# A change to a kernel

A Trainium2 kernel in raw Bass. Each change is traced through the code before it is run; then its result is given, and at the end why.

## The inputs

From the reference program:

~~~python
kernel_name = 'mk_xattn_ffn_d1_seqx_r4_d5b3d6'
~~~

The reference program's inputs, by name, type and shape:

~~~text
x: float32 [4, 512, 256]
ctx_1024: float32 [4, 512, 256]
L0_xattn_wq: float32 [256, 256]
L0_xattn_wk: float32 [256, 256]
L0_xattn_wv: float32 [256, 256]
L0_xattn_wo: float32 [256, 256]
L0_ffn_w1: float32 [4, 256, 1024]
L0_ffn_b1: float32 [4, 1024]
L0_ffn_w2: float32 [4, 1024, 256]
L0_ffn_b2: float32 [4, 256]
L0_ffn_wr: float32 [256, 4]
L0_ffn_br: float32 [4]
~~~

## The kernel

This version passes the check below. Parts that the changes do not touch are left out, as marked.

~~~python
import concourse.bass as bass
from concourse import mybir
from contextlib import ExitStack
F32 = mybir.dt.float32
F32R = mybir.dt.float32r
I32 = mybir.dt.int32
U32 = mybir.dt.uint32
ACT = mybir.ActivationFunctionType
ALU = mybir.AluOpType
X = mybir.AxisListType.X
P = 128
B, L, D = 4, 512, 256
NI = L // P
DC = D // P
# ... lines 15 to 17 left out
H, E = 1024, 4
HC = H // P
EPS = 1e-5
N = B * L
TS = 256
NS = TS // P
NT = (2 * N + E * (TS - 1)) // TS
# ... lines 25 to 27 left out
ROW = D + 1 + E
NOBODY = 2 * N
COLS = {}
# ... lines 31 to 34 left out
    COLS[_name] = (_at, _at + _n)
    _at += _n
NCONST = _at
def xattn_ffn_kernel(nc, x, ctx_in, wq, wk, wv, wo, w1, b1, w2, b2, wr, br, consts, out):
    with ExitStack() as stack:
        at = [16512]
        def place(name, shape, dt=F32):
            n = 4
            for s in shape[1:]:
                n *= s
            t = nc.alloc_sbuf_tensor_at(name, shape, dt, offset=at[0])
            at[0] += (n + 31) // 32 * 32
            return t
        def sem(name):
            return stack.enter_context(nc.semaphore(name))
        rows = nc.dram_tensor("rows_by_expert", (ROWS, ROW), F32)
        out_rows = out.rearrange("b t d -> (b t) d")
        ct = place("constants", [P, NCONST])
        def const(name, rows_=P):
            a, z = COLS[name]
            return ct[0:rows_, a:z]
        w1raw = place("w1raw", [P, E, DC, H])
        w2hi = place("w2hi", [P, E, HC, D], F32R)
        w2lo = place("w2lo", [P, E, HC, D], F32R)
        b1t = place("b1t", [P, E, HC])
        table = place("tile_table", [1, 2, NT], I32)
        fillrow = place("fill_row", [1, E], I32)
        sofar = place("chosen_so_far", [P, B * NI + 1, E])
        gam = place("gelu_b1", [P, E * HC])
        gamhi = place("gelu_b1_hi", [P, E * HC], F32R)
        gamlo = place("gelu_b1_lo", [P, E * HC], F32R)
# ... lines 66 to 72 left out
        prods = place("products", [P, 2, 4, D])
        fx = place("folded_x", [P, NI, D])
        fc = place("folded_ctx", [P, NI, D])
        fct = place("folding_ctx", [P, 2, D])
# ... lines 77 to 93 stand in the diff
        vare = place("var_eps", [P, NI, 1])
        nmr = place("neg_mean_rstd", [P, NI, 1])
        stats2 = place("stats2", [P, NI, 6])
        mv2 = place("mean_var2", [P, NI, 2])
        rstd2 = place("rstd2", [P, NI, 1])
        vare2 = place("var_eps2", [P, NI, 1])
        nmr2 = place("neg_mean_rstd2", [P, NI, 1])
# ... lines 101 to 134 left out
        at[0] = phases
        w1hi = place("w1hi", [P, 2, DC, H], F32R)
        w1lo = place("w1lo", [P, 2, DC, H], F32R)
        start_hs = at[0]
        hs = place("hidden", [P, HC, TS])
        kb = place("row_shift", [P, E, D])
        xhi = place("xhat_hi", [P, 2, DC, TS], F32R)
        xlo = place("xhat_lo", [P, 2, DC, TS], F32R)
# ... lines 143 to 148 stand in the diff
        hlo = place("hidden_lo", [P, 2, HC, TS], F32R)
        yk = place("y_shifted", [P, NS, D])
        yg = place("y_gated", [P, 2, NS, D])
        end_b = at[0]
        at[0] = start_hs
        b2b = place("b2_all", [P, E, D])
        ck = place("gelu_b1_w2", [P, E, D])
        assert at[0] <= start_hhi
# ... lines 157 to 167 stand in the diff
        s_dfull, s_dfree = sem("bank01_full"), sem("bank01_free")
        s_b1x, s_b1t = sem("b1_transposed"), sem("b1_copied")
        s_mv, s_rstd, s_xn, s_fx, s_fc = [sem(n) for n in ("x_stats", "x_rstd", "x_normed", "x_folded", "ctx_folded")]
        s_kq, s_kev, s_prod, s_cross = [sem(n) for n in ("kq_spectra", "k_copied", "kq_products", "cross_ready")]
        s_inv, s_even, s_corr, s_ntop, s_exp6, s_mix = [sem(n) for n in
            ("inverse_ready", "even_copied", "corr_ready", "neg_max_ready", "exp6_ready", "mix_ready")]
        s_cwo, s_cwoc, s_vwo, s_vwoc, s_mt, s_mtc, s_att, s_x1 = [sem(n) for n in
            ("ctx_wo_ready", "ctx_wo_copied", "value_wo_ready", "value_wo_copied", "mix_transposed", "mix_t_copied",
             "att_ready", "x1_ready")]
        s_mv2, s_rstd2, s_xhat, s_log, s_gap, s_exg = [sem(n) for n in
            ("x1_stats", "x1_rstd", "xhat_ready", "logits_ready", "gap_ready", "exp_gap_ready")]
        s_chosen, s_pre, s_rank, s_route, s_table = [sem(n) for n in
            ("chosen_ready", "prefix_ready", "prefix_read", "route_ready", "table_ready")]
        s_scat = [sem(f"scattered{i}") for i in range(2)]
        s_blank, s_fill, s_x1out = sem("blank_ready"), sem("padding_written"), sem("x1_written")
        s_dve, s_pool = sem("vector_step"), sem("gpsimd_step")
        s_gam, s_gamhi, s_gamlo, s_ck, s_kb = [sem(n) for n in
            ("gelu_b1_ready", "gelu_b1_hi_ready", "gelu_b1_lo_ready", "c_ready", "row_shift_ready")]
        s_xg = [sem(f"tile_in{i}") for i in range(2)]
        s_tr, s_xhi, s_xlo, s_w1hi, s_w1lo = [sem(n) for n in
# ... lines 188 to 199 stand in the diff
        KF = HC // 2
        def in_pairs(eng, tile, first, last):
            pairs = (last + 1 - first) // 2
# ... lines 203 to 210 left out
        def _(sp):
            def load_x(b):
                if b >= 2:
                    sp.wait_ge(s_fx, b - 1)
                sp.dma_start(xn[:, b % 2, :, :], x[b].rearrange("(i p) d -> p i d", p=P)).then_inc(s_xin[b % 2], 16)
            def load_residual(b):
                if b >= 2:
                    sp.wait_ge(s_x1out, 16 * (b - 1))
                    sp.wait_ge(s_xhat, b - 1)
                sp.dma_start(xs[:, b % 2, :, :], x[b].rearrange("(p i) d -> p i d", p=P)).then_inc(s_xres[b % 2], 16)
            def load_ctx(b):
                if b >= 2:
# ... lines 223 to 241 stand in the diff
            sp.dma_start(wr_s[:, :, :], wr.rearrange("(c p) n -> p c n", p=P)).then_inc(s_wr, 16)
# ... lines 243 to 250 stand in the diff
                sp.dma_start(rows[a:a + TS, :].rearrange("(s p) c -> p s c", p=P), blank[:, :, :].broadcast_to((P, NS, ROW))).then_inc(s_fill, 16)
            for b in range(B):
                if b + 2 < B:
                    load_x(b + 2)
                    load_ctx(b + 2)
                sp.wait_ge(s_x1, b + 1)
# ... lines 257 to 265 stand in the diff
            for e in range(E):
                r = sp.value_load(fillrow[0:1, e:e + 1], min_val=e * REGION, max_val=e * REGION + N)
                sp.dma_start(rows[bass.ds(r, TS), :].rearrange("(s p) c -> p s c", p=P), blank[:, :, :].broadcast_to((P, NS, ROW))).then_inc(s_fill, 16)
            sp.wait_ge(s_fill, 16 * (SPARE + E))
            for r in range(2):
                sp.wait_ge(s_scat[r], 16 * 2 * NI * (B // 2))
            def load_tile(t, r, turn, first=False):
# ... lines 273 to 279 stand in the diff
            in_pairs(sp, load_tile, 2, NT - 1)
        @block.gpsimd
        def _(pool):
            n = [0]
            def step(ins):
                ins.then_inc(s_pool, 1)
                n[0] += 1
# ... lines 287 to 298 stand in the diff
                    pool.wait_ge(read, b)
                step(nc.gpsimd.tensor_scalar(v[:, :, :], src[:, :, 1:2], EPS, None, ALU.add))
                step(nc.gpsimd.tensor_tensor(r[:, :, :], v[:, :, :], mhalf[:, :, :], ALU.pow))
                step(nc.gpsimd.tensor_tensor(v[:, :, :], src[:, :, 0:1], r[:, :, :], ALU.mult))
                nc.gpsimd.tensor_scalar(m[:, :, :], v[:, :, :], -1.0, None, ALU.mult).then_inc(done, 1)
            def fold_ctx(b):
                pool.wait_ge(s_cin[b % 2], 16 * (b // 2 + 1))
                if b:
                    pool.wait_ge(s_dfull, use_of["front", b - 1, 1] + 1)
                c = cs[:, b % 2, :, :]
                step(nc.gpsimd.tensor_tensor(fct[:, :, :], c[:, 0:2, :], c[:, 2:4, :], ALU.add))
                nc.gpsimd.tensor_tensor(fc[:, 2:4, :], c[:, 0:2, :], c[:, 2:4, :], ALU.subtract)
                nc.gpsimd.tensor_tensor(fc[:, 0, :], fct[:, 0, :], fct[:, 1, :], ALU.add)
                step(nc.gpsimd.tensor_tensor(fc[:, 1, :], fct[:, 0, :], fct[:, 1, :], ALU.subtract))
                nc.gpsimd.memset(mhalf[:, :, :], -0.5).then_inc(s_fc, 1)
            def cross_spectrum(b):
                for eo in range(2):
                    pool.wait_ge(s_prod, 2 * b + eo + 1)
                    if b:
                        pool.wait_ge(s_inv, 2 * b)
                    pr = prods[:, eo, :, :]
                    if eo == 0:
                        step(nc.gpsimd.tensor_scalar(cross[:, 0, 0, :], pr[:, 1, :], const("NOTDC"), None, ALU.mult))
                        nc.gpsimd.tensor_tensor(cross[:, 0, 0, :], cross[:, 0, 0, :], pr[:, 0, :], ALU.add)
                        step(nc.gpsimd.tensor_tensor(cross[:, 0, 1, :], pr[:, 3, :], pr[:, 2, :], ALU.subtract))
                        nc.gpsimd.tensor_copy(cross[0:1, 0, 1, :], prods[0:1, 0, 1, :]).then_inc(s_cross, 1)
                    else:
                        nc.gpsimd.tensor_tensor(cross[:, 1, 0, :], pr[:, 0, :], pr[:, 1, :], ALU.add)
                        nc.gpsimd.tensor_tensor(cross[:, 1, 1, :], pr[:, 3, :], pr[:, 2, :], ALU.subtract).then_inc(s_cross, 1)
            def scatter(b):
                r = b % 2
                pool.wait_ge(s_route, b + 1)
                pool.wait_ge(s_xhat, b + 1)
                for k in range(2):
                    for i in range(NI):
                        pool.indirect_dma_start(
                            out=rows[:, :], out_offset=bass.IndirectOffsetOnAxis(ap=pos[:, b, k, i:i + 1], axis=0),
                            in_=pay[:, r, i, :], in_offset=None, bounds_check=ROWS - 1,
# ... lines 337 to 365 stand in the diff
                pool.wait_ge(s_w1hi, 2 * t + 2)
                if not first:
                    pool.wait_ge(s_h, HC * (t - 1))
                for c in range(DC):
                    nc.gpsimd.tensor_tensor(w1lo[:, r, c, :], w1raw[:, bass.ds(e, 1), c, :].rearrange("p a h -> p (a h)"),
                                            w1hi[:, r, c, :].bitcast(F32), ALU.subtract).then_inc(s_w1lo, 1)
            def add_rows(t, r, first=False):
                pool.wait_ge(s_meta, 2 * t + 2)
                if not first:
                    pool.wait_ge(s_hold, t)
# ... lines 376 to 381 left out
                nc.gpsimd.tensor_tensor(hold[:, 1:2], hold[:, 0:1], hold[:, 0:1], ALU.add).then_inc(s_hold, 1)
# ... lines 383 to 387 left out
            def tile(t, r, turn, edge=None):
                if edge != "last":
                    split_w1(t + 1, 1 - r, edge == "first")
                if edge != "first":
                    add_rows(t - 1, 1 - r, edge == "second")
# ... lines 393 to 399 stand in the diff
            tile(0, 0, 0, "first")
            tile(1, 1, 0, "second")
            in_pairs(pool, tile, 2, NT - 2)
            tile(NT - 1, (NT - 1) % 2, (NT - 1) // 2, "last")
# ... lines 404 to 406 left out
        def _(act):
            nc_act = nc.scalar.activation
            def normed(b, src, dst, r, m, ready, done):
                act.wait_ge(ready, b + 1)
                for i in range(NI):
                    last = nc_act(dst[:, i, 0:D], src[:, i, :], ACT.Identity, bias=m[:, i, :], scale=r[:, i, :])
                last.then_inc(done, 1)
            def norm_x(b):
                normed(b, xn[:, b % 2, :, :], xn[:, b % 2, :, :], rstd, nmr, s_rstd, s_xn)
# ... lines 416 to 438 stand in the diff
                                  accum_out=sum6[:, 0, c, :])
                last.then_inc(s_exp6, 1)
            def values(b):
# ... lines 442 to 454 stand in the diff
                if b >= 2:
                    act.wait_ge(s_scat[b % 2], 16 * 2 * NI * (b // 2))
                normed(b, xs[:, b % 2, :, :], pay[:, b % 2, :, :], rstd2, nmr2, s_rstd2, s_xhat)
                for k in range(2):
                    from_bank(use_of["xhat", b, k], xt2[:, k, :])
# ... lines 460 to 490 stand in the diff
                nc_act(b1c[:, r, :], b1t[:, bass.ds(e, 1), :].rearrange("p a h -> p (a h)"), ACT.Copy).then_inc(s_b1c, 1)
            def split_x(t, r, first=False):
                act.wait_ge(s_tr, t + 1)
                if not first:
                    act.wait_ge(s_h, HC * (t - 1))
                nc_act(xhi[:, r, :, :], ps[:, XT, :], ACT.Copy).then_inc(s_xhi, 1)
            def gelus(t, r, first=False):
                act.wait_ge(s_b1c, t + 1)
                for h in range(HC):
                    act.wait_ge(s_h, HC * t + 2 * (h // 2) + 2)
                    if not first:
                        act.wait_ge(s_hlo, KF * (t - 1) + h // 2 + 1)
                    nc_act(hs[:, h, :], ps[:, HB + h // 2, (h % 2) * TS:(h % 2 + 1) * TS], ACT.Gelu,
                           bias=b1c[:, r, h:h + 1]).then_inc(s_gelu, 1)
# ... lines 505 to 509 left out
            act.wait_ge(s_x1, B)
# ... lines 511 to 515 left out
            tile(0, 0, 0, "first")
            in_pairs(act, tile, 1, NT - 2)
            tile(NT - 1, (NT - 1) % 2, (NT - 1) // 2, "last")
        @block.vector
        def _(dve):
            v = nc.vector
            n = [0]
            def step(ins):
                ins.then_inc(s_dve, 1)
                n[0] += 1
                dve.wait_ge(s_dve, n[0])
# ... lines 527 to 535 left out
            def stats_x(b):
                dve.wait_ge(s_xin[b % 2], 16 * (b // 2 + 1))
                moments(b, xn[:, b % 2, :, :], stats, mv, s_rstd, s_mv)
            def fold_x(b):
                dve.wait_ge(s_xn, b + 1)
                if b:
                    dve.wait_ge(s_dfull, use_of["front", b - 1, 3] + 1)
                a = xn[:, b % 2, :, :]
                step(v.tensor_tensor(fx[:, 2:4, :], a[:, 0:2, :], a[:, 2:4, :], ALU.subtract))
# ... lines 545 to 550 stand in the diff
                    dve.wait_ge(s_kev, 2 * b + eo + 1)
                    if b:
                        dve.wait_ge(s_cross, 2 * b - 1 + eo)
                    q = ps[:, QEV + 2 * eo, :].rearrange("p (r c) -> p r c", r=2)
                    v.tensor_tensor(prods[:, eo, 0:2, :], q, ks[:, eo, :, :], ALU.mult)
                    v.tensor_tensor(prods[:, eo, 2:4, :], q, ks[:, eo, ::-1, :], ALU.mult).then_inc(s_prod, 1)
# ... lines 557 to 564 stand in the diff
                for c in range(DC):
                    dve.wait_ge(s_corr, 2 * b + c + 1)
# ... lines 567 to 591 left out
            def add_att(b):
# ... lines 593 to 595 left out
                v.tensor_tensor(xb, ps[:, ATT:ATT + 2, :].rearrange("p a n -> p (a n)"), xb, ALU.add).then_inc(s_x1, 1)
                dve.wait_ge(s_x1, b + 1)
                moments(b, xs[:, b % 2, :, :], stats2, mv2, s_rstd2, s_mv2)
            def choose(b):
                dve.wait_ge(s_log, b + 1)
# ... lines 601 to 607 left out
                v.tensor_tensor(gap[:, :], best[:, :, 1], best[:, :, 0], ALU.subtract).then_inc(s_gap, 1)
# ... lines 609 to 621 left out
            def route(b):
                r = b % 2
                dve.wait_ge(s_pre, b + 1)
                v.tensor_tensor(rank[:, :, :], ps[:, LOG, 64:64 + NI * E].rearrange("p (i e) -> p i e", e=E),
                                const("REGION").rearrange("p (i e) -> p i e", e=E), ALU.add).then_inc(s_rank, 1)
                dve.wait_ge(s_rank, b + 1)
# ... lines 628 to 639 left out
                step(v.tensor_tensor(gate[:, :], exg[:, :], den[:, 1, :], ALU.mult))
                v.tensor_tensor(gsplit[:, 0, :, :], onehot[:, 0, :, :], den[:, 1, :].unsqueeze(2).broadcast_to((P, NI, E)), ALU.mult)
# ... lines 642 to 648 stand in the diff
                step(v.tensor_copy(scr[:, 0, :], scri[:, 1, :]))
                tiles, ends, jump = scr[:, 0, :], scr[:, 1, :], scr[:, 2, :]
# ... lines 651 to 657 left out
                step(v.tensor_tensor(gd[:, :, :], ge[:, :, :], jump.unsqueeze(2).broadcast_to((1, E, NT)), ALU.mult))
                step(v.tensor_reduce(tbf[:, 1, :], gd[:, :, :].rearrange("p e t -> p t e"), X, ALU.add))
# ... lines 660 to 688 stand in the diff
            step(v.tensor_tensor(ck[:, :, :].rearrange(flat), ps[:, CB:CB + 2, :].rearrange("p a n -> p (a n)"),
                                 b2b[:, :, :].rearrange(flat), ALU.add))
            v.tensor_tensor(kb[:, :, :], b2b[:, :, :], ck[:, :, :], ALU.subtract)
            step(v.tensor_reduce(csum[:, :], ck[:, :, :].rearrange("p e d -> p d e"), X, ALU.add))
            v.tensor_tensor(kb[:, :, :], kb[:, :, :], csum[:, :].unsqueeze(1).broadcast_to((P, E, D)), ALU.add).then_inc(s_kb, 1)
            def split_x(t, r):
                dve.wait_ge(s_xhi, t + 1)
                v.tensor_tensor(xlo[:, r, :, :].rearrange("p c n -> p (c n)"), ps[:, XT, :],
                                xhi[:, r, :, :].rearrange("p c n -> p (c n)").bitcast(F32), ALU.subtract).then_inc(s_xlo, 1)
            def split_h(t, r, early=False):
                if not early:
                    dve.wait_ge(s_f2, 2 * t - 2)
                for q in range(KF):
                    dve.wait_ge(s_gelu, HC * t + 2 * q + 2)
                    v.tensor_copy(hhi[:, r, 2 * q:2 * q + 2, :], hs[:, 2 * q:2 * q + 2, :]).then_inc(s_hhi, 1)
                    dve.wait_ge(s_hhi, KF * t + q + 1)
                    v.tensor_tensor(hlo[:, r, 2 * q:2 * q + 2, :], hs[:, 2 * q:2 * q + 2, :],
                                    hhi[:, r, 2 * q:2 * q + 2, :].bitcast(F32), ALU.subtract).then_inc(s_hlo, 1)
            def shift_y(t, first=False):
                e = dve.value_load(table[0:1, 0, bass.ds(t, 1)], min_val=0, max_val=E - 1)
                for s in range(NS):
                    dve.wait_ge(s_f2, 2 * t + s + 1)
                    if not first:
# ... lines 712 to 732 stand in the diff
            in_pairs(dve, tile, 2, NT - 2)
            tile(NT - 1, (NT - 1) % 2, (NT - 1) // 2, "last")
            shift_y(NT - 1)
        @block.tensor
        def _(pe):
            mm = nc.tensor.matmul
# ... lines 739 to 743 left out
            def front(b):
                for src, f, ready in ((0, fc, s_fc), (1, fx, s_fx)):
                    pe.wait_ge(ready, b + 1)
                    for c in range(DC):
                        bank = take_bank(use_of["front", b, 2 * src + c])
                        w = slice(c * P, (c + 1) * P)
                        quarters = bank[:, 0:2 * P].rearrange("p (r h n) -> p r h n", r=2, h=2)
                        mm(quarters[:, :, 0, :], f[:, 0, w], const("F_AA"), start=True, stop=True)
                        mm(quarters[:, :, 1, :], f[:, 1, w], const("F_AB"), start=True, stop=True)
                        for k in range(2):
                            last = mm(bank[:, 2 * P:4 * P], f[:, 2 + k, w],
                                      const("F_B")[:, k * D:(k + 1) * D], start=(k == 0), stop=(k == 1))
                        last.then_inc(s_dfull, 1)
            def project(b):
                pe.wait_ge(s_dfree, use_of["front", b, 3] + 1)
                for eo in range(2):
                    for src, w in ((0, wk_s), (1, wq_s)):
                        bk = KEV + 2 * eo + src
                        if b:
                            if src == 1:
                                pe.wait_ge(s_prod, 2 * b - 1 + eo)
                            elif eo == 1:
# ... lines 766 to 775 stand in the diff
                                          spec[:, src, c, (2 * eo + ri) * P:(2 * eo + ri + 1) * P], w[:, c, :],
                                          start=(c == 0), stop=(c == DC - 1))
                        last.then_inc(s_kq, 1)
            def inverse(b):
# ... lines 780 to 785 stand in the diff
                        dst = ps[:, INV + c, eo * TS:(eo + 1) * TS]
                        mm(dst, cross[:, eo, 0, w], const(g0), start=True, stop=False)
                        last = mm(dst, cross[:, eo, 1, w], const(g1), start=False, stop=True)
# ... lines 789 to 796 stand in the diff
                                      cs[:, b % 2, 2 * half + k, c * P:(c + 1) * P], wo_s[:, k, :],
                                      start=(k == 0), stop=(k == 1))
                    last.then_inc(s_cwo, 1)
                for c in range(DC):
                    for d in range(DC):
                        pe.wait_ge(s_cwoc, 2 * b + d + 1)
                        last = mm(ps[:, ATT + c, :], wv_s[:, d, c * P:(c + 1) * P],
                                  cwo[:, d, :, :].rearrange("p a n -> p (a n)"), start=(d == 0), stop=(d == DC - 1))
                    last.then_inc(s_vwo, 1)
# ... lines 806 to 816 left out
            def logits(b):
                pe.wait_ge(s_xhat, b + 1)
                for c in range(DC):
                    bank = take_bank(use_of["xhat", b, c])
                    for i in range(NI):
# ... lines 822 to 828 stand in the diff
                                  start=(c == 0), stop=(c == DC - 1))
                last.then_inc(s_log, 1)
            def prefix(b):
                pe.wait_ge(s_chosen, b + 1)
                dst = ps[:, LOG, 64:64 + NI * E]
                mm(dst, const("TRI"), chosen[:, :, :].rearrange("p i e -> p (i e)"), start=True, stop=False)
# ... lines 835 to 865 stand in the diff
                    j = e * HC + h
                    for k, (g, w) in enumerate(((gamhi, w2hi), (gamhi, w2lo), (gamlo, w2hi))):
                        last = mm(dst, g[:, j:j + 1].broadcast_to((P, P)), w[:, e, h, :],
                                  start=(h == 0 and k == 0), stop=(h == HC - 1 and k == 2))
            last.then_inc(s_ck, 1)
            def transpose_tile(t, r, turn, first=False):
                pe.wait_ge(s_xg[r], 16 * (turn + 1))
# ... lines 873 to 879 left out
            def up(t, r, first=False):
                pe.wait_ge(s_xlo, t + 1)
                pe.wait_ge(s_w1lo, 2 * t + 2)
                for h in range(HC):
                    if not first:
                        pe.wait_ge(s_gelu, HC * (t - 1) + 2 * (h // 2) + 2)
# ... lines 886 to 915 left out
            pe.wait_ge(s_x1, B)
            tile(0, 0, 0, "first")
            pe.wait_ge(s_kb, 1)
            tile(1, 1, 0, "second")
            in_pairs(pe, tile, 2, NT - 2)
            tile(NT - 1, (NT - 1) % 2, (NT - 1) // 2, "last")
# ... lines 922 to 977 left out
~~~

## The check

Each version is built for the chip and then run in the instruction-level simulator with its race detector on. The run must end, and the outputs must be finite and agree with the reference within bounds. A version can fail by a data race, a semaphore race, a deadlock, NaN or inf, wrong values, a read of memory that it has not written, or a refusal by the build. The simulator fills memory that was never written with NaN and refuses most reads of bytes that still belong to an earlier tile.

## Change 1, to the kernel above

~~~diff
--- before.py
+++ after.py
@@ -77,17 +77,17 @@
         cs = place("ctx_ring", [P, 2, NI, D])
         cross = place("cross_spectrum", [P, 2, 2, D])
         cwo = place("ctx_wo", [P, DC, 2, D])
+        xt2 = nc.alloc_sbuf_tensor_at("xhat_t", [P, DC, L], F32, offset=at[0] - DC * L * 4)
         vwo = place("value_wo", [P, DC, 2, D])
         mixt = place("mix_t", [P, DC, P])
         evens = place("even_part", [P, DC, TS])
         corr = place("corr", [P, DC, L])
-        xt2 = nc.alloc_sbuf_tensor_at("xhat_t", [P, DC, L], F32, offset=at[0] - DC * L * 4)
         wv_s = place("wv_s", [P, DC, D])
         wo_s = place("wo_s", [P, DC, D])
         wr_s = place("wr_s", [P, DC, E])
         br_s = place("br_s", [P, E])
         b1rows = place("b1rows", [E * HC, P])
-        w2stage = place("w2_stage", [P, 2, D])
+        w2stage = place("w2_stage", [P, 2, 2, D])
         stats = place("stats", [P, NI, 6])
         mv = place("mean_var", [P, NI, 2])
         rstd = place("rstd", [P, NI, 1])
@@ -143,6 +143,7 @@
         b1c = place("b1_tile", [P, 2, HC])
         idt = place("tokens_tile", [P, 2, NS, 1], I32)
         gt = place("gates_tile", [P, 2, NS, 1])
+        meta = place("rows_meta", [P, 2, NS, ROW - D])
         xg = place("rows_in", [P, 2, NS, ROW])
         start_hhi = at[0]
         hhi = place("hidden_hi", [P, 2, HC, TS], F32R)
@@ -157,11 +158,12 @@
         assert max(end_a, end_b) <= nc.sbuf_usable_end
         ps = stack.enter_context(nc.psum_tensor("banks", [P, 8, L], F32))
         SPEC, KEV, QEV, KOD, INV = 0, 2, 3, 4, 6
-        ATT, LOG, CNT = 4, 2, 2
-        XT, HB, YB, CB = 0, 1, 5, 6
+        ATT, LOG = 4, 7
+        XT, HB, YB, CB = 0, 1, 5, 5
         s_cst, s_wqk, s_wvo, s_wr, s_b1, s_b2, s_w1 = [sem(n) for n in
-            ("const_in", "wq_wk_in", "wv_wo_in", "wr_br_in", "b1_in", "b2_in", "w1_in")]
-        s_w2in, s_w2 = sem("w2_stage_in"), sem("w2_split")
+            ("rest_of_constants_in", "wq_wk_in", "wv_wo_in", "wr_br_in", "b1_in", "b2_in", "w1_in")]
+        s_fwd = sem("forward_transform_in")
+        s_w2in, s_w2hi, s_w2 = [sem(f"w2_stage_in{i}") for i in range(2)], sem("w2_hi_ready"), sem("w2_split")
         s_xin = [sem(f"x_in{i}") for i in range(2)]
         s_xres = [sem(f"residual_in{i}") for i in range(2)]
         s_cin = [sem(f"ctx_in{i}") for i in range(2)]
@@ -188,12 +190,12 @@
             ("tile_transposed", "xhat_hi_ready", "xhat_lo_ready", "w1_hi_ready", "w1_lo_ready")]
         s_b1c, s_h, s_gelu, s_hhi, s_hlo, s_f2 = [sem(n) for n in
             ("b1_tile_ready", "hidden_sums", "gelu_ready", "hidden_hi_ready", "hidden_lo_ready", "expert_out")]
-        s_hold = sem("wait_step_done")
+        s_hold, s_taken = sem("wait_step_done"), sem("meta_taken")
         s_yk, s_yg, s_meta, s_add = [sem(n) for n in ("y_shifted_ready", "y_gated_ready", "meta_ready", "added")]
-        uses = [("front", 0, k) for k in range(4)]
+        uses = [("front", b, k) for b in range(2) for k in range(4)]
         for b in range(B):
-            if b + 1 < B:
-                uses += [("front", b + 1, k) for k in range(4)]
+            if b + 2 < B:
+                uses += [("front", b + 2, k) for k in range(4)]
             uses += [("xhat", b, k) for k in range(2)]
         use_of = {u: n for n, u in enumerate(uses)}
         NUSE = len(uses)
@@ -223,19 +225,15 @@
                     sp.wait_ge(s_fc, b - 1)
                     sp.wait_ge(s_cwo, 2 * (b - 1))
                 sp.dma_start(cs[:, b % 2, :, :], ctx_in[b].rearrange("(i p) d -> p i d", p=P)).then_inc(s_cin[b % 2], 16)
-            def load_w2(k):
-                if k:
-                    sp.wait_ge(s_w2, k)
-                e, h = k // 4, 2 * (k % 4)
-                sp.dma_start(w2stage[:, :, :],
-                             w2[e, h * P:(h + 2) * P, :].rearrange("(h p) d -> p h d", p=P)).then_inc(s_w2in, 16)
+            fwd = COLS["G_RE"][0]
             load_x(0)
-            sp.dma_start(ct[:, :], consts).then_inc(s_cst, 16)
             load_ctx(0)
+            sp.dma_start(ct[:, 0:fwd], consts[:, 0:fwd]).then_inc(s_fwd, 16)
             sp.dma_start(wk_s[:, :, :], wk.rearrange("(c p) n -> p c n", p=P)).then_inc(s_wqk, 16)
             sp.dma_start(wq_s[:, :, :], wq.rearrange("(c p) n -> p c n", p=P)).then_inc(s_wqk, 16)
             load_x(1)
             load_ctx(1)
+            sp.dma_start(ct[:, fwd:NCONST], consts[:, fwd:NCONST]).then_inc(s_cst, 16)
             sp.dma_start(wv_s[:, :, :], wv.rearrange("(c p) n -> p c n", p=P)).then_inc(s_wvo, 16)
             sp.dma_start(wo_s[:, :, :], wo.rearrange("(c p) n -> p c n", p=P)).then_inc(s_wvo, 16)
             sp.dma_start(b1rows[:, :], b1.rearrange("e (h p) -> (e h) p", p=P)).then_inc(s_b1, 16)
@@ -243,8 +241,6 @@
             sp.dma_start(br_s[:, :], br.partition_broadcast(P)).then_inc(s_wr, 16)
             load_residual(0)
             load_residual(1)
-            for k in range(4):
-                load_w2(k)
             sp.wait_ge(s_blank, 2)
             for k in range(SPARE):
                 a = E * REGION + k * TS
@@ -257,9 +253,6 @@
                 sp.dma_start(out[b].rearrange("(p i) d -> p i d", p=P), xs[:, b % 2, :, :]).then_inc(s_x1out, 16)
                 if b + 2 < B:
                     load_residual(b + 2)
-                if b < 3:
-                    for k in range(4 * b + 4, 4 * b + 8):
-                        load_w2(k)
             sp.wait_ge(s_x1, B)
             sp.dma_start(b2b[:, :, :], b2.partition_broadcast(P)).then_inc(s_b2, 16)
             sp.wait_ge(s_table, 1)
@@ -273,7 +266,7 @@
                 a = sp.value_load(table[0:1, 1, bass.ds(t, 1)], min_val=0, max_val=ROWS - TS)
                 if not first:
                     sp.wait_ge(s_tr, t - 1)
-                    sp.wait_ge(s_meta, 2 * t - 2)
+                    sp.wait_ge(s_taken, t - 1)
                 sp.dma_start(xg[:, r, :, :], rows[bass.ds(a, TS), :].rearrange("(s p) c -> p s c", p=P)).then_inc(s_xg[r], 16)
             load_tile(0, 0, 0, True)
             load_tile(1, 1, 0, True)
@@ -287,12 +280,6 @@
                 pool.wait_ge(s_pool, n[0])
             def load_w1(e):
                 pool.dma_start(w1raw[:, e, :, :], w1[e].rearrange("(c p) h -> p c h", p=P)).then_inc(s_w1, 16)
-            def split_w2(k):
-                pool.wait_ge(s_w2in, 16 * (k + 1))
-                e, h = k // 4, 2 * (k % 4)
-                step(nc.gpsimd.tensor_copy(w2hi[:, e, h:h + 2, :], w2stage[:, :, :]))
-                nc.gpsimd.tensor_tensor(w2lo[:, e, h:h + 2, :], w2stage[:, :, :], w2hi[:, e, h:h + 2, :].bitcast(F32),
-                                        ALU.subtract).then_inc(s_w2, 1)
             def rsqrt(b, src, v, r, m, ready, done, read):
                 pool.wait_ge(ready, b + 1)
                 if b:
@@ -337,29 +324,30 @@
                             oob_is_err=True).then_inc(s_scat[r], 16)
             step(nc.gpsimd.memset(mhalf[:, :, :], -0.5))
             step(nc.gpsimd.memset(hold[:, :], 0.0))
-            load_w1(0)
             fold_ctx(0)
             rsqrt(0, mv, vare, rstd, nmr, s_mv, s_rstd, s_xn)
+            load_w1(0)
+            fold_ctx(1)
+            rsqrt(1, mv, vare, rstd, nmr, s_mv, s_rstd, s_xn)
+            load_w1(1)
             step(nc.gpsimd.memset(blank[:, :, :], 0.0))
             nc.gpsimd.memset(blank[:, :, D:D + 1].bitcast(I32), NOBODY).then_inc(s_blank, 1)
             nc.gpsimd.memset(sofar[:, 0, :], 0.0).then_inc(s_blank, 1)
-            fold_ctx(1)
-            rsqrt(1, mv, vare, rstd, nmr, s_mv, s_rstd, s_xn)
-            load_w1(1)
+            pool.wait_ge(s_cst, 16)
             cross_spectrum(0)
             for b in range(B):
-                if b < 2:
+                if b + 1 < B:
+                    cross_spectrum(b + 1)
+                if b + 2 < B:
                     load_w1(b + 2)
-                for k in range(4 * b, 4 * b + 4):
-                    split_w2(k)
-                    if k % 4 == 1:
-                        rsqrt(b, mv2, vare2, rstd2, nmr2, s_mv2, s_rstd2, s_xhat)
-                        if b + 1 < B:
-                            cross_spectrum(b + 1)
-                if b + 2 < B:
                     rsqrt(b + 2, mv, vare, rstd, nmr, s_mv, s_rstd, s_xn)
                     fold_ctx(b + 2)
-                scatter(b)
+                if b == B - 1:
+                    scatter(b - 1)
+                rsqrt(b, mv2, vare2, rstd2, nmr2, s_mv2, s_rstd2, s_xhat)
+                if 0 < b < B - 1:
+                    scatter(b - 1)
+            scatter(B - 1)
             last_token = pool.to_reg(N - 1)
             def split_w1(t, r, first=False):
                 e = pool.value_load(table[0:1, 0, bass.ds(t, 1)], min_val=0, max_val=E - 1)
@@ -393,7 +381,6 @@
             pool.wait_ge(s_x1, B)
             pool.wait_ge(s_table, 1)
             pool.wait_ge(s_w1, 16 * E)
-            split_w1(0, 0, True)
             for q in range(2):
                 pool.wait_ge(s_scat[q], 16 * 2 * NI * (B // 2))
             pool.wait_ge(s_x1out, 16 * B)
@@ -416,23 +403,36 @@
             def from_bank(use, dst):
                 act.wait_ge(s_dfull, use + 1)
                 nc_act(dst, ps[:, SPEC + use % 2, :], ACT.Copy).then_inc(s_dfree, 1)
-            def front(b):
+            def front(b, src):
                 if b:
                     act.wait_ge(s_kq, 4 * b)
-                for k in range(4):
+                for k in (2 * src, 2 * src + 1):
                     from_bank(use_of["front", b, k], spec[:, k // 2, k % 2, :])
+            def load_w2(k):
+                e, h = k // 4, 2 * (k % 4)
+                act.dma_start(w2stage[:, k % 2, :, :],
+                              w2[e, h * P:(h + 2) * P, :].rearrange("(h p) d -> p h d", p=P)).then_inc(s_w2in[k % 2], 16)
+            def split_w2(k):
+                if k + 1 < 4 * E:
+                    if k:
+                        act.wait_ge(s_w2, k)
+                    load_w2(k + 1)
+                act.wait_ge(s_w2in[k % 2], 16 * (k // 2 + 1))
+                e, h = k // 4, 2 * (k % 4)
+                nc_act(w2hi[:, e, h:h + 2, :], w2stage[:, k % 2, :, :], ACT.Copy).then_inc(s_w2hi, 1)
             def copy_k(b):
                 for eo in range(2):
                     act.wait_ge(s_kq, 4 * b + 2 * eo + 1)
                     if b:
                         act.wait_ge(s_prod, 2 * b - 1 + eo)
                     nc_act(ks[:, eo, :, :], ps[:, KEV + 2 * eo, :], ACT.Copy).then_inc(s_kev, 1)
-            def evens_exp(b):
+            def evens_copy(b):
                 for c in range(DC):
                     act.wait_ge(s_inv, 2 * b + c + 1)
                     if b:
                         act.wait_ge(s_corr, 2 * b - 1 + c)
                     nc_act(evens[:, c, :], ps[:, INV + c, 0:TS], ACT.Copy).then_inc(s_even, 1)
+            def exp_top(b):
                 act.wait_ge(s_ntop, b + 1)
                 for c in range(DC):
                     last = nc_act(ex6[:, c, 0:KTOP], top[:, c, 0:KTOP], ACT.Exp, bias=ntop[:, c, :],
@@ -442,13 +442,14 @@
                 for c in range(DC):
                     act.wait_ge(s_cwo, 2 * b + c + 1)
                     if b:
-                        act.wait_ge(s_vwo, 2 * b)
+                        act.wait_ge(s_log, b)
                     nc_act(cwo[:, c, :, :], ps[:, INV + c, :], ACT.Copy).then_inc(s_cwoc, 1)
                 for c in range(DC):
                     act.wait_ge(s_vwo, 2 * b + c + 1)
                     if b:
                         act.wait_ge(s_att, b)
                     nc_act(vwo[:, c, :, :], ps[:, ATT + c, :], ACT.Copy).then_inc(s_vwoc, 1)
+            def copy_mix(b):
                 act.wait_ge(s_mt, b + 1)
                 nc_act(mixt[:, :, :], ps[:, INV, 0:D], ACT.Copy).then_inc(s_mtc, 1)
             def norm_x1(b):
@@ -460,31 +461,55 @@
             def exp_gap(b):
                 act.wait_ge(s_gap, b + 1)
                 nc_act(exg[:, :], gap[:, :], ACT.Exp).then_inc(s_exg, 1)
+            load_w2(0)
             norm_x(0)
+            front(0, 0)
+            front(0, 1)
+            norm_x(1)
+            copy_k(0)
+            front(1, 0)
+            front(1, 1)
             act.wait_ge(s_b1x, 1)
             nc_act(b1t[:, :, :], ps[:, INV + 1, 0:E * HC], ACT.Copy).then_inc(s_b1t, 1)
-            front(0)
-            norm_x(1)
-            copy_k(0)
-            for b in range(B):
-                evens_exp(b)
-                if b + 1 < B:
-                    front(b + 1)
-                values(b)
-                if b + 1 < B:
-                    copy_k(b + 1)
-                norm_x1(b)
-                if b + 2 < B:
-                    norm_x(b + 2)
-                exp_gap(b)
+            act.wait_ge(s_b1t, 1)
             nc_act(gam[:, :], b1t[:, :, :], ACT.Gelu).then_inc(s_gam, 1)
             act.wait_ge(s_gam, 1)
             nc_act(gamhi[:, :], gam[:, :], ACT.Copy).then_inc(s_gamhi, 1)
+            split_w2(0)
+            evens_copy(0)
+            exp_top(0)
+            k = 1
+            for b in range(B):
+                if b + 1 < B:
+                    copy_k(b + 1)
+                    split_w2(k)
+                    k += 1
+                values(b)
+                if b + 2 < B:
+                    norm_x(b + 2)
+                copy_mix(b)
+                if b + 1 < B:
+                    evens_copy(b + 1)
+                if b + 2 < B:
+                    front(b + 2, 0)
+                if b + 1 < B:
+                    exp_top(b + 1)
+                    split_w2(k)
+                    k += 1
+                if b + 2 < B:
+                    front(b + 2, 1)
+                norm_x1(b)
+                for _ in range(3 if b < B - 1 else 0):
+                    split_w2(k)
+                    k += 1
+                exp_gap(b)
+            assert k == 4 * E
             def split_w1(t, r, first=False):
                 e = act.value_load(table[0:1, 0, bass.ds(t, 1)], min_val=0, max_val=E - 1)
                 if not first:
                     act.wait_ge(s_h, HC * (t - 1))
                     act.wait_ge(s_w1lo, 2 * t - 2)
+                    act.wait_ge(s_gelu, HC * (t - 1))
                 for c in range(DC):
                     nc_act(w1hi[:, r, c, :], w1raw[:, bass.ds(e, 1), c, :].rearrange("p a h -> p (a h)"),
                            ACT.Copy).then_inc(s_w1hi, 1)
@@ -545,6 +570,11 @@
                 step(v.tensor_tensor(a[:, 0:2, :], a[:, 0:2, :], a[:, 2:4, :], ALU.add))
                 v.tensor_tensor(fx[:, 0, :], a[:, 0, :], a[:, 1, :], ALU.add)
                 v.tensor_tensor(fx[:, 1, :], a[:, 0, :], a[:, 1, :], ALU.subtract).then_inc(s_fx, 1)
+            def split_w2(k):
+                dve.wait_ge(s_w2hi, k + 1)
+                e, h = k // 4, 2 * (k % 4)
+                v.tensor_tensor(w2lo[:, e, h:h + 2, :], w2stage[:, k % 2, :, :], w2hi[:, e, h:h + 2, :].bitcast(F32),
+                                ALU.subtract).then_inc(s_w2, 1)
             def products(b):
                 for eo in range(2):
                     dve.wait_ge(s_kq, 4 * b + 2 * eo + 2)
@@ -557,8 +587,6 @@
             def top_lags(b):
                 for c in range(DC):
                     dve.wait_ge(s_even, 2 * b + c + 1)
-                    if b:
-                        dve.wait_ge(s_log, b)
                     odd = ps[:, INV + c, TS:2 * TS]
                     v.tensor_tensor(corr[:, c, 0:TS], evens[:, c, :], odd, ALU.add)
                     v.tensor_tensor(corr[:, c, TS:L], evens[:, c, :], odd, ALU.subtract).then_inc(s_corr, 1)
@@ -642,7 +670,7 @@
                 step(v.tensor_tensor(gsplit[:, 1, :, :], onehot[:, 1, :, :], gate[:, :].unsqueeze(2).broadcast_to((P, NI, E)), ALU.mult))
                 v.tensor_tensor(pay[:, r, :, D + 1:ROW], gsplit[:, 0, :, :], gsplit[:, 1, :, :], ALU.add).then_inc(s_route, 1)
             def tile_table():
-                cnt = ps[0:1, CNT, 96:96 + E]
+                cnt = ps[0:1, LOG, 96:96 + E]
                 v.tensor_scalar(scri[:, 0, :], cnt, float(TS - 1), None, ALU.add)
                 step(v.tensor_tensor(fillrow[:, :], cnt, const("REGION", 1)[:, 0:E], ALU.add))
                 step(v.tensor_scalar(scri[:, 1, :], scri[:, 0, :], 8, None, ALU.arith_shift_right))
@@ -660,29 +688,43 @@
                 step(v.scalar_tensor_tensor(tbf[:, 2, :], const("TILE", 1), float(TS), tbf[:, 1, :], ALU.mult, ALU.add))
                 v.tensor_copy(table[:, 0, :], tbf[:, 0, :])
                 v.tensor_copy(table[:, 1, :], tbf[:, 2, :]).then_inc(s_table, 1)
-            dve.wait_ge(s_cst, 16)
             v.memset(lg[:, :, :], -3.0e38)
             stats_x(0)
             fold_x(0)
             stats_x(1)
+            products(0)
             fold_x(1)
-            products(0)
             dve.wait_ge(s_blank, 2)
             dve.wait_ge(s_wr, 32)
+            dve.wait_ge(s_cst, 16)
+            top_lags(0)
+            dve.wait_ge(s_gamhi, 1)
+            v.tensor_tensor(gamlo[:, :], gam[:, :], gamhi[:, :].bitcast(F32), ALU.subtract).then_inc(s_gamlo, 1)
+            split_w2(0)
+            k = 1
             for b in range(B):
-                top_lags(b)
+                if b + 1 < B:
+                    products(b + 1)
+                if b:
+                    route(b - 1)
+                if b + 2 < B:
+                    stats_x(b + 2)
+                if b + 1 < B:
+                    split_w2(k)
+                    k += 1
+                if b + 2 < B:
+                    fold_x(b + 2)
                 add_att(b)
                 if b + 1 < B:
-                    products(b + 1)
-                if b + 2 < B:
-                    stats_x(b + 2)
+                    top_lags(b + 1)
+                    split_w2(k)
+                    k += 1
                 choose(b)
-                if b + 2 < B:
-                    fold_x(b + 2)
-                route(b)
+                for _ in range(3 if b < B - 1 else 0):
+                    split_w2(k)
+                    k += 1
+            route(B - 1)
             tile_table()
-            dve.wait_ge(s_gamhi, 1)
-            v.tensor_tensor(gamlo[:, :], gam[:, :], gamhi[:, :].bitcast(F32), ALU.subtract).then_inc(s_gamlo, 1)
             dve.wait_ge(s_ck, 1)
             dve.wait_ge(s_b2, 16)
             flat = "p e d -> p (e d)"
@@ -712,21 +754,33 @@
                         dve.wait_ge(s_yg, 2 * t - 1 + s)
                     v.tensor_tensor(yk[:, s, :], ps[:, YB + s, 0:D], kb[:, bass.ds(e, 1), :].rearrange("p a d -> p (a d)"),
                                     ALU.add).then_inc(s_yk, 1)
-            def take_meta(t, r, turn, first=False):
-                e = dve.value_load(table[0:1, 0, bass.ds(t, 1)], min_val=0, max_val=E - 1)
+            def take_in(t, r, turn, first=False):
                 dve.wait_ge(s_xg[r], 16 * (turn + 1))
                 if not first:
+                    dve.wait_ge(s_meta, 2 * t - 2)
+                v.tensor_copy(meta[:, r, :, :], xg[:, r, :, D:ROW]).then_inc(s_taken, 1)
+            def pass_meta(t, r, first=False):
+                e = dve.value_load(table[0:1, 0, bass.ds(t, 1)], min_val=0, max_val=E - 1)
+                dve.wait_ge(s_taken, t + 1)
+                if not first:
                     dve.wait_ge(s_add, 32 * (t - 1))
-                v.tensor_copy(idt[:, r, :, :], xg[:, r, :, D:D + 1].bitcast(I32)).then_inc(s_meta, 1)
-                v.tensor_copy(gt[:, r, :, :], xg[:, r, :, bass.ds(e + (D + 1), 1)]).then_inc(s_meta, 1)
+                v.tensor_copy(idt[:, r, :, :], meta[:, r, :, 0:1].bitcast(I32)).then_inc(s_meta, 1)
+                v.tensor_copy(gt[:, r, :, :], meta[:, r, :, bass.ds(e + 1, 1)]).then_inc(s_meta, 1)
             def tile(t, r, turn, edge=None):
                 if edge != "last":
+                    take_in(t + 1, 1 - r, turn + r, edge == "first")
                     split_x(t + 1, 1 - r)
                 split_h(t, r, edge in ("first", "second"))
                 if edge != "first":
                     shift_y(t - 1, edge == "second")
-                take_meta(t, r, turn, edge in ("first", "second"))
+                pass_meta(t, r, edge in ("first", "second"))
+            e = dve.value_load(table[0:1, 0, 0:1], min_val=0, max_val=E - 1)
+            for c in range(DC):
+                dve.wait_ge(s_w1hi, c + 1)
+                v.tensor_tensor(w1lo[:, 0, c, :], w1raw[:, bass.ds(e, 1), c, :].rearrange("p a h -> p (a h)"),
+                                w1hi[:, 0, c, :].bitcast(F32), ALU.subtract).then_inc(s_w1lo, 1)
             dve.wait_ge(s_kb, 1)
+            take_in(0, 0, 0, True)
             split_x(0, 0)
             tile(0, 0, 0, "first")
             tile(1, 1, 0, "second")
@@ -766,10 +820,8 @@
                                 pe.wait_ge(s_kev, 2 * b)
                             else:
                                 pe.wait_ge(s_kev, 2 * b - 1)
-                            if eo == 1:
-                                pe.wait_ge(s_x1, b)
-                            elif src == 0 and b >= 2:
-                                pe.wait_ge(s_rank, b - 1)
+                            if eo == 1 and b >= 2:
+                                pe.wait_ge(s_x1, b - 1)
                         for ri in range(2):
                             for c in range(DC):
                                 last = mm(ps[:, bk, ri * D:(ri + 1) * D],
@@ -780,6 +832,8 @@
                 pe.wait_ge(s_cross, 2 * b + 2)
                 if b:
                     pe.wait_ge(s_mtc, b)
+                if b >= 2:
+                    pe.wait_ge(s_rank, b - 1)
                 for c in range(DC):
                     w = slice(c * P, (c + 1) * P)
                     for eo, (g0, g1) in enumerate((("G_RE", "G_IE"), ("G_RO", "G_IO"))):
@@ -789,8 +843,11 @@
                     last.then_inc(s_inv, 1)
             def values(b):
                 pe.wait_ge(s_corr, 2 * b + 2)
-                pe.wait_ge(s_prod, 2 * b + 2)
-                for c in range(DC):
+                if b + 1 < B:
+                    pe.wait_ge(s_prod, 2 * b + 4)
+                for c in range(DC):
+                    if c == 1 and b:
+                        pe.wait_ge(s_rank, b)
                     for half in range(2):
                         for k in range(2):
                             last = mm(ps[:, INV + c, half * D:(half + 1) * D],
@@ -822,7 +879,7 @@
                         last = nc.tensor.transpose(bank[:, i * P:(i + 1) * P], pay[:, b % 2, i, c * P:(c + 1) * P], ident)
                     last.then_inc(s_dfull, 1)
                 pe.wait_ge(s_dfree, use_of["xhat", b, 1] + 1)
-                pe.wait_ge(s_kev, 2 * min(b + 1, B - 1) + 1)
+                pe.wait_ge(s_corr, 2 * min(b + 2, B))
                 for i in range(NI):
                     for c in range(DC):
                         last = mm(ps[:, LOG, i * E:(i + 1) * E], xt2[:, c, i * P:(i + 1) * P], wr_s[:, c, :],
@@ -835,31 +892,36 @@
                 last = mm(dst, const("ONES"), sofar[:, NI * b:NI * (b + 1), :].rearrange("p i e -> p (i e)"),
                           start=False, stop=True)
                 if b == B - 1:
-                    last = mm(ps[:, CNT, 96:96 + E], const("ONES"), sofar[:, B * NI, :], start=True, stop=True)
+                    last = mm(ps[:, LOG, 96:96 + E], const("ONES"), sofar[:, B * NI, :], start=True, stop=True)
                 last.then_inc(s_pre, 1)
+            pe.wait_ge(s_fwd, 16)
+            front(0)
+            pe.wait_ge(s_wqk, 32)
+            project(0)
+            front(1)
             pe.wait_ge(s_cst, 16)
             pe.wait_ge(s_b1, 16)
             nc.tensor.transpose(ps[:, INV + 1, 0:E * HC], b1rows[:, :], const("IDENT", E * HC)[:, 0:E * HC]).then_inc(s_b1x, 1)
-            front(0)
-            pe.wait_ge(s_wqk, 32)
-            project(0)
             pe.wait_ge(s_b1t, 1)
+            inverse(0)
             pe.wait_ge(s_wvo, 32)
             pe.wait_ge(s_wr, 32)
-            inverse(0)
             for b in range(B):
                 if b + 1 < B:
-                    front(b + 1)
+                    project(b + 1)
+                if b:
+                    prefix(b - 1)
                 values(b)
                 attend(b)
                 if b + 1 < B:
-                    project(b + 1)
+                    inverse(b + 1)
+                if b + 2 < B:
+                    front(b + 2)
                 logits(b)
-                if b + 1 < B:
-                    inverse(b + 1)
-                prefix(b)
+            prefix(B - 1)
             pe.wait_ge(s_w2, 4 * E)
             pe.wait_ge(s_gamlo, 1)
+            pe.wait_ge(s_x1, B)
             for e in range(E):
                 dst = ps[:, CB + e // 2, (e % 2) * D:(e % 2 + 1) * D]
                 for h in range(HC):
~~~

### Trace

1. Hunks in order.
 - `xt2` moves from corr's bytes to cwo's, and `w2stage` becomes two slots (2048 to 4096 bytes).
 - `meta` is added (80 bytes).
 - `LOG` goes 2→7, `CNT` goes away, `CB` goes 6→5. New semaphores are `s_fwd`, `s_w2hi`, `s_w2in[2]` and `s_taken`.
 - `uses` puts front(0) and front(1) first.
 - SP splits the constants load and drops the w2 loads. `load_tile` waits on `s_taken`.
 - Pool loses `split_w2` and `split_w1(0)`, and scatters run one batch late.
 - ACT loads w2 and makes w2hi, its order changes, and `split_w1` gains a `s_gelu` wait.
 - DVE makes w2lo, runs `route` late, and takes `take_in`, `pass_meta` and w1lo of tile 0.
 - PE is reordered, with new guards on banks 4, 5 and 7.

2. Does xt2 collide with cwo? Both are 2*512*4 = 2*2*256*4 = 4096 bytes. ACT `values(b)` writes cwo after `s_log >= b`, so logits(b-1) has read xt2. `norm_x1(b)` writes xt2 after ACT has waited `s_vwo` 2b+2, so PE has read cwo. Corr now stands alone, so top_lags rightly loses its `s_log` wait. The new xt2 would matter if `b2b`, loaded after `s_x1 >= B`, overlapped it. The line that sets `phases` is left out, so no overlap is shown.

3. Bank 7 carries the b1 transpose (0:32), inverse c=1, values c=1, logits (0:16), prefix (64:80) and counts (96:100).
 - PE order for b=1: project(2), prefix(0), values(1), attend(1), inverse(2), front(3), logits(1).
 - Prefix(0) waits `s_chosen` 1, after choose read the logits. Values(1) c=1 waits `s_rank` 1, after DVE read the prefix.
 - Logits(1) waits `s_corr` 6. top_lags(2) has read bank 7, and the ACT copy precedes it through `s_even`. The last trip uses min(5,4)*2 = 8, already complete.
 - Prefix's `start=True` clears has_written bits and not data, by the Trainium skill's PSUM page, so finished logits survive. The count matmul is a group of its own in the same bank, after the prefix group has stopped. tile_table reads it and no later printed user takes bank 7.

4. Banks 4 and 5 hold KOD/QOD and ATT. Project(b+1) now precedes values(b).
 - Values(b) waits `s_prod` 2b+4. Products(b+1) waited `s_kev` too, so both readers are finished. At b=3 the wait of b=2 (8) already covers all.
 - Project(b), b>=2, waits `s_x1` b-1 for attend(b-2). Project(1) precedes every attend.
 - Bank 2 no longer holds logits, so the dropped `s_rank` wait has nothing to guard.
 - CB is banks 5 and 6. PE adds `s_x1 >= B` before it, and bank 6 was last copied before attend's matmuls into ATT (`s_mtc`). YB shares those banks, and `s_kb` stands before tile 1. The exact place of the first YB matmul is left out.

5. W2 pipeline. The split count is 1 + 5*3 = 16 on ACT and on DVE. ACT split(k) waits `s_w2 >= k`, then loads k+1 into slot (k-1)%2, which DVE split(k-1) has released; that DVE step waited `s_w2hi`, so ACT's read is over too. `s_w2in` waits: k=0 16, k=2 32, k=15 128, one DMA in flight per semaphore. PE waits `s_w2` 16.

6. Start-up deadlock? Pool fold_ctx(1) waits `s_dfull` 2 from front(0), which needs only `s_fc`, `s_fx` and `s_fwd`. ACT norm_x(1) precedes copy_k(0); it needs rsqrt(1), fed by DVE stats_x(1) before products(0). PE front(1) follows project(0), matching ACT's `s_kq` 4. After the b1 transpose PE waits for `s_b1t` before inverse(0). `fwd` assumes the F_ columns precede G_RE; the COLS table is left out.

7. Trip b=0. ACT split(1) needs DVE split(0), after top_lags(0). DVE fold_x(2) needs norm_x(2), after ACT values(0), which needs products(1), already issued. ACT front(2,0) precedes exp_top(1), so front(2) gets its banks. Use numbers 8..11 then xhat 12, 13 agree on PE and ACT. ACT splits 4 and 5 need DVE splits after choose(0), and exp_gap(0) comes after those. A wait inside choose(0) for `s_exg` 1, this trip's exp_gap, would block; some lines of choose are left out, but the exg reader shown is in route, which is now in the next trip.

8. Trips 1 and 3 on Pool. Scatter(0) runs in trip 1 after mv2 rsqrt(1), and norm_x1(2) needs `s_scat[0]` 128, fine. Trip 3 does scatter(2), whose route(2) precedes add_att(3), then rsqrt(3). Scatter(2) waits `s_xhat` 3, so its increments follow ACT's wait on the same semaphore.

9. Tile metadata. take_in(t+1) gets turn+r: t=0 gives 0, t=1 gives 1. load_tile(t) waits `s_taken` t-1, so the slot of t-2 is free. Meta's slot waits `s_meta` 2t-2. DVE's early table load follows two waited `step`s issued after the table write; DVE is strict FIFO by the Trainium skill's TensorE page, so the table has landed.

10. `s_w1lo` now has two incrementing engines: DVE for tile 0, Pool from tile 1. Can Pool's increments meet `s_w1lo >= 2`? Pool waits `s_w1hi` 4, from ACT split_w1(1). If ACT splits w1 before x in its left-out `tile`, Pool may increment before DVE. Data stay safe even so: PE up(0) waits `s_xlo` 1 first, and DVE issues that after w1lo(0).

11. Which order does ACT have? The old b1c reuse had no gelu wait. It was covered only by `s_tr` ← load_tile(t) ← `s_meta` 2t-2 ← DVE after split_h(t-2) ← gelus, which needs ACT split_x(t) ahead of split_w1(t). With `s_meta` replaced by `s_taken` that chain breaks, and the added `s_gelu` HC*(t-1) replaces it. This points to split_x(1) first. Its `s_tr` 2 needs transpose(1) into bank 0, which must follow DVE's read of tile 0 (`s_xlo` 1), after w1lo(0). Pool's increments then follow DVE's, though lines 505-509 and 873-879 are not visible.

12. No step reaches a certain failure. The riskiest new access is w1lo's shared semaphore, closed by `pe.wait_ge(s_xlo, t + 1)` for the data and by the chain of step 11 for the increments. Remaining doubts are that semaphore and the unseen layout around `phases`. The forecast is a pass.

Verdict before the run: it passes the check (chance of passing: 71 in 100).

### Result

The version passed the check.

## Why change 1 passed

A near version failed with a semaphore race:

~~~text
SemaphoreRace: Activation (I-880) waits for semaphore $108 w2_stage_in >= 16, which can be met by Activation (I-839) (incremented it to 16) and also by Activation (I-878) (incremented it to 32): on hardware the wait may pass after either.
~~~

From that version to this one (the hunks that bear on the fault; 5 others are left out):

~~~diff
--- before.py
+++ after.py
@@ -160,9 +160,9 @@
         SPEC, KEV, QEV, KOD, INV = 0, 2, 3, 4, 6
         ATT, LOG = 4, 7
-        XT, HB, YB, CB = 0, 1, 5, 6
+        XT, HB, YB, CB = 0, 1, 5, 5
         s_cst, s_wqk, s_wvo, s_wr, s_b1, s_b2, s_w1 = [sem(n) for n in
             ("rest_of_constants_in", "wq_wk_in", "wv_wo_in", "wr_br_in", "b1_in", "b2_in", "w1_in")]
         s_fwd = sem("forward_transform_in")
-        s_w2in, s_w2hi, s_w2 = sem("w2_stage_in"), sem("w2_hi_ready"), sem("w2_split")
+        s_w2in, s_w2hi, s_w2 = [sem(f"w2_stage_in{i}") for i in range(2)], sem("w2_hi_ready"), sem("w2_split")
         s_xin = [sem(f"x_in{i}") for i in range(2)]
         s_xres = [sem(f"residual_in{i}") for i in range(2)]
@@ -412,5 +412,5 @@
                 e, h = k // 4, 2 * (k % 4)
                 act.dma_start(w2stage[:, k % 2, :, :],
-                              w2[e, h * P:(h + 2) * P, :].rearrange("(h p) d -> p h d", p=P)).then_inc(s_w2in, 16)
+                              w2[e, h * P:(h + 2) * P, :].rearrange("(h p) d -> p h d", p=P)).then_inc(s_w2in[k % 2], 16)
             def split_w2(k):
                 if k + 1 < 4 * E:
@@ -418,5 +418,5 @@
                         act.wait_ge(s_w2, k)
                     load_w2(k + 1)
-                act.wait_ge(s_w2in, 16 * (k + 1))
+                act.wait_ge(s_w2in[k % 2], 16 * (k // 2 + 1))
                 e, h = k // 4, 2 * (k % 4)
                 nc_act(w2hi[:, e, h:h + 2, :], w2stage[:, k % 2, :, :], ACT.Copy).then_inc(s_w2hi, 1)
~~~

The place where the near version broke is the w2 prefetch now issued by ACT. `split_w2(k)` calls `load_w2(k + 1)` before it waits for stage `k`, so two loads can be in flight.

The near version counted both on one `s_w2in`. In `split_w2(0)` the wait for 16 (I-880) follows load 0 (likely I-839) and load 1 (likely I-878, "incremented it to 32"). The message says that either may meet the wait.

Here the loads use `s_w2in[k % 2]` and the wait is `16 * (k // 2 + 1)`. Load 1 raises only the odd semaphore, so only load 0 can give the even one its 16. The next even load, 2, is issued in `split_w2(1)`, after ACT's wait for load 0 and after `act.wait_ge(s_w2, k)`. Each semaphore thus has one load in flight, and the last wait, for k = 15, is 128.

The deciding rule is the message's: a wait must not be reachable through an increment that is ordered neither after the wait nor after the increments that the wait counts. The Trainium skill's DMA page gives the chip's reason. A load's increments arrive engine by engine, so two loads sharing a semaphore can fill a count before the first has landed. It asks for one semaphore per in-flight slot. No chip run is shown.

The trace in hindsight. Step 5 decided it: the two-slot waits 16, 32 and 128 recount correctly, as does "one DMA in flight per semaphore".

A loose claim, in step 6: `s_dfull` 2 "needs only s_fc, s_fx and s_fwd". The second increment comes from the `src` 0 half of `front(0)`, before `pe.wait_ge(ready, b + 1)` on `s_fx`, so `s_fx` is not needed. The no-deadlock conclusion stands.

Step 11 infers ACT's `tile` order and the transpose's guard from left-out lines; steps 2, 4, 6 and 7 also leave unseen lines open. The pass settles for the checker that `s_w1lo`, raised by DVE and then Pool, raises no complaint, and that the layout around `phases` holds. It does not show that step 11's inferred chain is the reason.

To carry over. When a change prefetches DMA k+1 before a wait that counts DMA k but not DMA k+1, check that the two count on different semaphores, and that the next DMA on each semaphore is issued only after the wait for the previous one, or is otherwise ordered after the previous one's increments.
